# A change to a kernel

A Trainium2 kernel in Tile for eight cores. Each change is traced through the code before it is run; then its result is given, and at the end why.

## The inputs

From the reference program:

~~~python
kernel_name = 'mk_sandwich_d1_jaxref_r8_1efdc5'
~~~

The reference program's inputs, by name, type and shape, before any split over the cores:

~~~text
L0_attn_in_sequence_bwc: bfloat16 [2, 2048, 128]
L0_attn_projection_1nck: bfloat16 [1, 16, 128, 8]
L0_attn_halves: bfloat16 [16, 28]
L0_attn_diagonals_nk: bfloat16 [16, 8]
L0_attn_mixer_w: bfloat16 [128, 128]
L0_attn_mixer_b: bfloat16 [128]
L0_ffn_gate_w: bfloat16 [8, 128]
L0_ffn_beta: bfloat16 [8]
L0_ffn_gate_proj_w: bfloat16 [8, 128, 256]
L0_ffn_up_proj_w: bfloat16 [8, 128, 256]
L0_ffn_down_proj_w: bfloat16 [8, 256, 128]
L0_ffn_shared_gate_w: bfloat16 [1, 128, 256]
L0_ffn_shared_up_w: bfloat16 [1, 128, 256]
L0_ffn_shared_down_w: bfloat16 [1, 256, 128]
~~~

## The kernel

This version passes the check below.

~~~python
from contextlib import ExitStack
import ml_dtypes
import numpy as np
import concourse.bass as bass
from concourse import mybir
A = mybir.AluOpType
F = mybir.ActivationFunctionType
X = mybir.AxisListType.X
bf = mybir.dt.bfloat16
f32 = mybir.dt.float32
E = mybir.EngineType
EPS = 1e-5
KSEL = 3
CHUNKS = ((0,), (1, 2), (3,))
TIE = 1e-6
def input_shard_spec():
    return {"L0_attn_in_sequence_bwc": ("core_a", ("core_b", "hbm"), None)}
def _consts():
    mask = np.kron(np.eye(16), np.ones((8, 8))).astype(np.float32)
    sym = np.zeros((8, 8, 36), np.float32)
    iu, ju = np.triu_indices(8, 1)
    for n, (i, j) in enumerate(zip(iu, ju)):
        sym[i, j, n] = 1
        sym[j, i, n] = 1
    for d in range(8):
        sym[d, d, 28 + d] = 1
    sym = np.tile(sym.reshape(8, 288), (16, 1))
    tie = np.tile(-TIE / 2 * np.arange(8, dtype=np.float32), (128, 1))
    s3 = np.zeros((128, 2), np.float32)
    s3[:, 1] = 1
    s3[1] = (1, -1)
    return np.concatenate([mask, sym, tie, s3], 1).astype(ml_dtypes.bfloat16)
def kernel(tc, ins, outs):
    nc = tc.nc
    x = ins["L0_attn_in_sequence_bwc"]
    out = outs[0]
    c1_d = nc.inline_tensor(_consts(), name="c1")
    V, S, P, T = nc.vector, nc.scalar, nc.gpsimd, nc.tensor
    mm = T.matmul
    with ExitStack() as es:
        sb = es.enter_context(tc.sbuf_pool(name="sb", bufs=1))
        wk = es.enter_context(tc.sbuf_pool(name="wk", bufs=2))
        fw = {
            n: es.enter_context(tc.sbuf_pool(name="f" + n, bufs=b)) for n, b in (("sg", 19), ("hh", 6), ("xet", 8))
        }
        psg = es.enter_context(tc.psum_pool(name="psg", bufs=2))
        psu = es.enter_context(tc.psum_pool(name="psu", bufs=2))
        psm = es.enter_context(tc.psum_pool(name="psm", bufs=2))
        psa = es.enter_context(tc.psum_pool(name="psa", bufs=1))
        es.enter_context(tc.manual_schedule(engines={E.PE, E.DVE, E.Activation, E.SP}))
        def pst(tag, shape, dt=f32):
            pool = {"pg": psg, "pu": psu, "pm": psm, "aa": psa, "ab": psa}[tag]
            return pool.tile(shape, dt, name=tag)
        def sbt(shape, dt, name):
            return sb.tile(shape, dt, name=name)
        def bc(ap, n):
            return ap.rearrange("p (t o) -> p t o", o=1).to_broadcast([128, ap.shape[1], n])
        xs = sbt([128, 4, 128], bf, "xs")
        nc.sync.dma_start(out=xs[:, 0:3], in_=x[0, 0:384].rearrange("(p t) c -> p t c", t=3))
        nc.scalar.dma_start(out=xs[:, 3], in_=x[0, 384:512].rearrange("(a i) c -> i a c", i=2))
        q = sbt([128, 16, 8], bf, "q")
        nc.scalar.dma_start(out=q[:], in_=ins["L0_attn_projection_1nck"][0].rearrange("n c k -> c n k"))
        c1t = sbt([128, 426], bf, "c1t")
        nc.sync.dma_start(out=c1t[:], in_=c1_d[:, :])
        msk, sym, tie, s3 = c1t[:, 0:128], c1t[:, 128:416], c1t[:, 416:424], c1t[0:3, 424:426]
        hd = sbt([128, 36], bf, "hd")
        hv = ins["L0_attn_halves"][:, :].rearrange("n (o i) -> n o i", o=1).to_broadcast([16, 8, 28])
        dv = ins["L0_attn_diagonals_nk"][:, :].rearrange("n (o i) -> n o i", o=1).to_broadcast([16, 8, 8])
        nc.sync.dma_start(out=hd[:, 0:28], in_=hv)
        nc.sync.dma_start(out=hd[:, 28:36], in_=dv)
        gwt = sbt([128, 8], bf, "gwt")
        nc.sync.dma_start(out=gwt[:], in_=ins["L0_ffn_gate_w"][:, :].rearrange("e c -> c e"))
        wm = sbt([128, 128], bf, "wm")
        nc.sync.dma_start(out=wm[:], in_=ins["L0_attn_mixer_w"][:, :])
        bcol = sbt([128, 1], bf, "bcol")
        nc.sync.dma_start(out=bcol[:], in_=ins["L0_attn_mixer_b"][:].rearrange("(c o) -> c o", o=1))
        betat = sbt([128, 8], bf, "betat")
        nc.sync.dma_start(out=betat[:], in_=ins["L0_ffn_beta"][:].partition_broadcast(128))
        wg = sbt([128, 9, 256], bf, "wg")
        wu = sbt([128, 9, 256], bf, "wu")
        wd = sbt([128, 9, 2, 128], bf, "wd")
        nc.sync.dma_start(out=wg[:, 8], in_=ins["L0_ffn_shared_gate_w"][0])
        nc.sync.dma_start(out=wu[:, 8], in_=ins["L0_ffn_shared_up_w"][0])
        nc.sync.dma_start(out=wd[:, 8], in_=ins["L0_ffn_shared_down_w"][0].rearrange("(p j) h -> p j h", j=2))
        def load_experts(w, name, h):
            e = slice(h * 4, h * 4 + 4)
            pat = "e (p j) h -> p e j h" if w is wd else "e h m -> h e m"
            kw = {"j": 2} if w is wd else {}
            return nc.sync.dma_start(out=w[:, e], in_=ins[f"L0_ffn_{name}_proj_w"][e].rearrange(pat, **kw))
        load_experts(wg, "gate", 0)
        warm = sbt([128, 128], bf, "warm")
        V.memset(warm[:], 0.5)
        idf = sbt([128, 128], f32, "idf")
        V.memset(idf[:], 0.0)
        P.affine_select(
            out=idf[:], in_=idf[:], compare_op=A.not_equal, fill=1.0, base=0,
            pattern=[[-1, 128]], channel_multiplier=1,
        )
        dum = sbt([128, 2], f32, "dum")
        V.memset(dum[:], 1.0)
        epst = sbt([128, 1], f32, "epst")
        V.memset(epst[:], EPS)
        nhalf = sbt([128, 2], f32, "nhalf")
        V.memset(nhalf[:], -0.5)
        S.activation(dum[:, 0:1], dum[:, 1:2], F.Sqrt)
        pid = nc.vector.partition_id()
        base = (pid // 4) * 4
        idt = sbt([128, 128], bf, "idt")
        V.tensor_copy(idt[:], idf[:])
        idb = idt[:]
        jg = sbt([128, 144], bf, "jg")
        V.tensor_scalar(jg[:, 0:128], idf[:], -1.0 / 128, None, A.add)
        jc = jg[:, 0:128]
        def keep_warm(tile, n):
            for _ in range(n):
                mm(tile, warm[:], warm[:], start=True, stop=True)
        dt0 = pst("ab", [128, 128])
        keep_warm(dt0[:], 18)
        sall = sbt([128, 8, 8], f32, "sall")
        och = [sbt([128, len(ts), 128], bf, f"och{c}") for c, ts in enumerate(CHUNKS)]
        every = [sbt([(128, 128, 64)[c], 8, (1, 2, 2)[c], 128], bf, f"ev{c}") for c in range(3)]
        cc = es.enter_context(
            tc.collective(
                replica_groups=[list(range(8))], shared_outs=[sall[:]] + [ev[:] for ev in every], sems=4
            )
        )
        xt = sbt([128, 4, 128], bf, "xt")
        st = sbt([128, 4, 6], f32, "st")
        mv = sbt([128, 4, 2], f32, "mv")
        for h in range(2):
            px = pst("pm", [128, 2, 128], bf)
            for i in range(2):
                T.transpose(px[:, i], xs[:, 2 * h + i], idb)
            S.copy(xt[:, 2 * h : 2 * h + 2], px[:])
        keep_warm(dt0[:], 5)
        for t in range(4):
            V.bn_stats(st[:, t], xs[:, t])
        for t in range(4):
            V.bn_aggr(mv[:, t], st[:, t])
        m1, v1 = mv[:, :, 0], mv[:, :, 1]
        v1e = sbt([128, 4], f32, "v1e")
        V.tensor_scalar(v1e[:], v1, EPS, None, A.add)
        rr1 = sbt([128, 4], f32, "rr1")
        V.reciprocal(rr1[:], v1e[:])
        qf = q[:].rearrange("c n k -> c (n k)")
        pq = pst("pu", [128, 128])
        mm(pq[:], jc, qf, start=True, stop=True)
        pqt = pst("pu", [128, 128])
        mm(pqt[:], qf, jc, start=True, stop=True)
        qhl = sbt([128, 2, 128], bf, "qhl")
        S.copy(qhl[:, 0], pq[:])
        r1 = sbt([128, 4], f32, "r1")
        S.activation(r1[:], rr1[:], F.Sqrt)
        sd1 = sbt([128, 4], f32, "sd1")
        S.activation(sd1[:], v1e[:], F.Sqrt)
        V.tensor_tensor(qhl[:, 1], pq[:], qhl[:, 0], A.subtract)
        mp = sbt([128, 8, 36], bf, "mp")
        P.tensor_tensor(
            mp[:],
            sym.rearrange("p (j i) -> p j i", j=8),
            hd[:].rearrange("p (o i) -> p o i", o=1).to_broadcast([128, 8, 36]),
            A.mult,
        )
        keep_warm(dt0[:], 3)
        pz = [pst("pg", [128, 2, 128]) for _ in range(2)]
        for k in range(2):
            for t in range(4):
                mm(
                    pz[t // 2][:, t % 2], xt[:, t], qhl[:, k],
                    start=(k == 0 and t % 2 == 0), stop=(k == 1 and t % 2 == 1),
                )
        zs = sbt([128, 4, 128], bf, "zs")
        V.tensor_tensor(zs[:, 0:2], pz[0][:], bc(r1[:, 0:2], 128), A.mult)
        for i in range(2):
            S.activation(zs[:, 2 + i], pz[1][:, i], F.Copy, scale=r1[:, 2 + i : 3 + i])
        qct = sbt([128, 128], f32, "qct")
        S.copy(qct[:], pqt[:])
        sd3 = sbt([128, 4, 3], bf, "sd3")
        P.tensor_copy(sd3[:, :, 0], sd1[:])
        P.tensor_copy(sd3[:, :, 1], sd3[:, :, 0])
        P.tensor_tensor(sd3[:, :, 2], sd1[:], sd3[:, :, 0], A.subtract)
        keep_warm(dt0[:], 3)
        psd = pst("pu", [3, 4, 128], bf)
        for t in range(4):
            T.transpose(psd[:, t], sd3[:, t], idb)
        sdt = sbt([3, 4, 128], bf, "sdt")
        S.copy(sdt[:], psd[:])
        pt = pst("aa", [128, 128])
        for t in range(4):
            mm(pt[:], zs[:, t], zs[:, t], start=(t == 0), stop=(t == 3))
        keep_warm(dt0[:], 6)
        m8 = sbt([128, 8], f32, "m8")
        V.tensor_reduce(m8[:], mp[:], X, A.add)
        tm = sbt([128, 128], f32, "tm")
        V.tensor_tensor(tm[:], pt[:], msk, A.mult)
        sc = sbt([128, 8], f32, "sc")
        V.tensor_reduce(sc[:], tm[:].rearrange("p (n l) -> p l n", n=16), X, A.add)
        mbd = sbt([128, 16, 8], f32, "mbd")
        P.tensor_tensor(
            mbd[:],
            msk.rearrange("p (n l) -> p n l", n=16),
            m8[:].rearrange("p (o l) -> p o l", o=1).to_broadcast([128, 16, 8]),
            A.mult,
        )
        inc = cc.remote_dma_broadcast_einops(
            sall[:], sc[:], remote_sem=cc.sems[0], repeat="R p f -> S p R f"
        )
        cc.wait_inc(cc.sems[0], inc, acquire=[sall[:]])
        pgc = pst("pu", [128, 8])
        mm(pgc[:], jc, gwt[:], start=True, stop=True)
        S.activation(jg[:, 128:136], pgc[:], F.Copy, scale=0.5)
        V.scalar_tensor_tensor(jg[:, 136:144], pgc[:], 0.5, jg[:, 128:136], A.mult, A.subtract)
        e1 = sbt([128, 4], f32, "e1")
        P.tensor_scalar(e1[:], v1e[:], EPS, None, A.mult)
        bt = sbt([128, 8], f32, "bt")
        V.scalar_tensor_tensor(bt[:], betat[:], 0.5, tie, A.mult, A.add)
        pqm = pst("pu", [128, 128])
        mm(pqm[:], mbd[:].rearrange("p n l -> p (n l)"), qct[:], start=True, stop=True)
        keep_warm(dt0[:], 5)
        qmt = sbt([128, 128], f32, "qmt")
        S.copy(qmt[:], pqm[:])
        pw = pst("pu", [128, 136])
        mm(pw[:], wm[:], jg[:, 0:136], start=True, stop=False)
        mm(pw[:, 128:136], wm[:], jg[:, 136:144], start=False, stop=True)
        wma = sbt([128, 136], f32, "wma")
        S.copy(wma[:], pw[:])
        pb = pst("pu", [3, 136])
        s3f = sbt([3, 2], f32, "s3f")
        P.tensor_copy(s3f[:], s3)
        bh = sbt([3, 136], bf, "bh")
        b3c = bcol[:].to_broadcast([128, 3])
        mm(pb[:], b3c, jg[:, 0:136], start=True, stop=False)
        mm(pb[:, 128:136], b3c, jg[:, 136:144], start=False, stop=True)
        keep_warm(dt0[:], 3)
        S.copy(bh[:], pb[:])
        pxg = pst("pg", [128, 4, 8])
        for t in range(4):
            for k in range(2):
                mm(
                    pxg[:, t], xt[:, t], jg[:, 128 + 8 * k : 136 + 8 * k],
                    start=(t == 0 and k == 0), stop=(t == 3 and k == 1),
                )
        xg = sbt([128, 4, 8], f32, "xg")
        S.copy(xg[:], pxg[:])
        ssum = sbt([128, 8], f32, "ssum")
        ssum_i = V.tensor_reduce(ssum[:], sall[:, bass.ds(base, 4), :].rearrange("p r l -> p l r"), X, A.add)
        for h in range(2):
            for w, name in ((wg, "gate"), (wu, "up"), (wd, "down")):
                if w is wg and h == 0:
                    continue
                tc.add_manual_dep(
                    load_experts(w, name, h).ins,
                    ssum_i.ins.name,
                    mybir.DependencyInfo(mybir.DependencyClass.Sync, mybir.DependencyReason.DATA),
                    reason="exchange first",
                )
        sbd = sbt([128, 16, 8], f32, "sbd")
        V.tensor_tensor(
            sbd[:],
            msk.rearrange("p (n l) -> p n l", n=16),
            ssum[:].rearrange("p (o l) -> p o l", o=1).to_broadcast([128, 16, 8]),
            A.mult,
        )
        bs = sbt([3, 136], f32, "bs")
        V.tensor_scalar(bs[:], bh[:], s3f[:, 1:2], None, A.mult)
        b3 = sbt([3, 136], bf, "b3")
        V.scalar_tensor_tensor(b3[:], pb[:], s3f[:, 0:1], bs[:], A.mult, A.add)
        pv = pst("pm", [128, 136])
        mm(pv[:], sbd[:].rearrange("p n l -> p (n l)"), wma[:], start=True, stop=True)
        vv = sbt([128, 136], f32, "vv")
        S.copy(vv[:], pv[:])
        keep_warm(dt0[:], 5)
        pw2 = pst("pm", [128, 136])
        mm(pw2[:], qmt[:], vv[:], start=True, stop=True)
        w2 = sbt([128, 2, 136], bf, "w2")
        S.copy(w2[:, 0], pw2[:])
        V.tensor_tensor(w2[:, 1], pw2[:], w2[:, 0], A.subtract)
        pu_ = [pst(g, [128, 128]) for g in ("pg", "pu", "aa", "ab")]
        pug = pst("pm", [128, 4, 8])
        for t in range(4):
            mm(pu_[t][:], sdt[:, t], b3[:, 0:128], start=True, stop=False)
        for t in range(4):
            mm(pug[:, t], sdt[:, t], b3[:, 128:136], start=(t == 0), stop=False)
        for t in range(4):
            mm(pu_[t][:], xt[:, t], w2[:, 0, 0:128], start=False, stop=False)
        for t in range(4):
            mm(pu_[t][:], xt[:, t], w2[:, 1, 0:128], start=False, stop=True)
        for t in range(4):
            for k in range(2):
                mm(pug[:, t], xt[:, t], w2[:, k, 128:136], start=False, stop=(t == 3 and k == 1))
        dt1 = pst("pu", [128, 128])
        keep_warm(dt1[:], 42)
        ss = sbt([128, 4], f32, "ss")
        c2 = sbt([128, 4], f32, "c2")
        for t in range(4):
            ja = wk.tile([128, 128], f32, name="ja")
            S.activation(ja[:], pu_[t][:], F.Square, accum_out=ss[:, t : t + 1])
        for t in (2, 3, 0, 1):
            jb = wk.tile([128, 128], f32, name="jb")
            V.scalar_tensor_tensor(
                jb[:], pu_[t][:], 1.0 / 64, xs[:, t], A.mult, A.mult, accum_out=c2[:, t : t + 1]
            )
        t4 = {n: sbt([128, 4], f32, n) for n in ("a4", "ra", "g1", "g2", "p4", "v3", "rv", "r2", "r3")}
        r4s = {n: sbt([128, 4, 8], f32, n) for n in ("lg", "lh", "lr", "lb", "mx", "sel", "th")}
        r2, r3 = t4["r2"], t4["r3"]
        y1 = sbt([128, 4, 128], f32, "y1")
        x2 = sbt([128, 4, 128], bf, "x2")
        def make_y1(t):
            V.scalar_tensor_tensor(y1[:, t], pu_[t][:], r2[:, t : t + 1], xs[:, t], A.mult, A.add)
        V.scalar_tensor_tensor(t4["a4"][:], ss[:], 1.0 / 128, e1[:], A.mult, A.add)
        V.reciprocal(t4["ra"][:], t4["a4"][:])
        S.activation(r2[:], t4["ra"][:], F.Sqrt)
        V.scalar_tensor_tensor(t4["g1"][:], ss[:], 1.0 / 128, t4["ra"][:], A.mult, A.mult)
        V.tensor_tensor(t4["g2"][:], t4["g1"][:], v1e[:], A.add)
        V.tensor_tensor(t4["p4"][:], c2[:], r2[:], A.mult)
        V.tensor_tensor(r4s["lh"][:], pug[:], bc(r2[:], 8), A.mult)
        V.tensor_tensor(t4["v3"][:], t4["p4"][:], t4["g2"][:], A.add)
        V.tensor_tensor(r4s["lg"][:], r4s["lh"][:], xg[:], A.add)
        V.reciprocal(t4["rv"][:], t4["v3"][:])
        S.activation(r3[:], t4["rv"][:], F.Sqrt)
        S.activation(dum[:, 0:1], dum[:, 1:2], F.Silu)
        def make_x2(eng, t):
            eng.tensor_scalar(x2[:, t], y1[:, t], m1[:, t : t + 1], r3[:, t : t + 1], A.subtract, A.mult)
        xb = [None] * 3
        def make_xb(c):
            ts = CHUNKS[c]
            pxt = pst("pm", [128, len(ts), 128], bf)
            for i, t in enumerate(ts):
                T.transpose(pxt[:, i], x2[:, t], idb)
            if c == 0:
                keep_warm(dt1[:], 9)
            xb[c] = sbt([128, len(ts), 128], bf, f"xb{c}")
            V.tensor_copy(xb[c][:], pxt[:])
        cw = sbt([128, 4, 8], bf, "cw")
        make_y1(0)
        V.tensor_tensor(r4s["lr"][:], r4s["lg"][:], bc(r3[:], 8), A.mult)
        S.activation(r4s["th"][:], r4s["lr"][:], F.Tanh)
        make_x2(V, 0)
        V.tensor_tensor(
            r4s["lb"][:], r4s["lr"][:], bt[:].rearrange("p (o e) -> p o e", o=1).to_broadcast([128, 4, 8]), A.add
        )
        for t in range(4):
            V.max(r4s["mx"][:, t], r4s["lb"][:, t])
        make_xb(0)
        V.tensor_tensor(r4s["sel"][:], r4s["lb"][:], r4s["mx"][:, :, 1:2].to_broadcast([128, 4, 8]), A.is_ge)
        V.scalar_tensor_tensor(cw[:], r4s["th"][:], 1.0, r4s["sel"][:], A.add, A.mult)
        singles = [(e,) for e in (8, 0, 1, 2, 3, 4, 5, 6, 7)]
        steps = [(0, es_) for es_ in ((8,), (0, 1), (2, 3), (4, 5), (6, 7))]
        steps += [(1, es_) for es_ in singles]
        steps += [(2, es_) for es_ in ((8, 0), (1, 2), (3, 4), (5, 6), (7,))]
        NS = len(steps)
        first = {c: min(n for n in range(NS) if steps[n][0] == c) for c in range(3)}
        last = {c: max(n for n in range(NS) if steps[n][0] == c) for c in range(3)}
        sgs, pus, xes, hhs = {}, {}, {}, {}
        acc = [None] * 3
        ct = sbt([8, 4, 128], bf, "ct")
        cbc = sbt([128, 8, 4, 128], bf, "cbc")
        def new(n, tile):
            c, es_ = steps[n]
            w = len(es_) * 2 * len(CHUNKS[c]) * 128
            return tile[:, 0:w].rearrange("p (k j t q) -> p k j t q", k=len(es_), j=2, t=len(CHUNKS[c]))
        def project(n, tag, w, rhs):
            pt_ = new(n, pst(tag, [128, 512]))
            for k, e in enumerate(steps[n][1]):
                for j in range(2):
                    mm(pt_[:, k, j], w[:, e, j::2], rhs[k], start=True, stop=True)
            return pt_
        def gate(n):
            c, es_ = steps[n]
            pg = project(n, "pg", wg, [xb[c][:]] * len(es_))
            sgs[n] = new(n, fw["sg"].tile([128, 512], bf, name="sg"))
            S.activation(sgs[n], pg, F.Silu)
        def up(n):
            pus[n] = project(n, "pu", wu, xes[n])
        def hidden(n):
            hhs[n] = new(n, fw["hh"].tile([128, 512], bf, name="hh"))
            V.tensor_tensor(hhs[n], sgs[n], pus[n], A.mult)
        def by_pe(n):
            return n < NS and steps[n][0] == 0 and 0 < n <= KSEL
        def scaled(n):
            c, es_ = steps[n]
            t0, nt = CHUNKS[c][0], len(CHUNKS[c])
            xes[n] = [xb[c][:]] * len(es_)
            routed = [e for e in es_ if e != 8]
            if not routed:
                return
            e0, ne = routed[0], len(routed)
            xet = fw["xet"].tile([128, ne, nt, 128], bf, name="xet")
            xin = xb[c][:].rearrange("p (o t) q -> p o t q", o=1).to_broadcast([128, ne, nt, 128])
            if by_pe(n):
                ps = pst("pm", [128, ne, nt, 128])
                for k, e in enumerate(routed):
                    mm(
                        ps[:, k], idt[0:8, e : e + 1].to_broadcast([8, 128]), ct[:, t0 : t0 + nt],
                        start=True, stop=True,
                    )
                V.tensor_tensor(xet[:], ps[:], xin, A.mult)
            else:
                P.tensor_tensor(xet[:], xin, cbc[:, e0 : e0 + ne, t0 : t0 + nt], A.mult)
            for k, e in enumerate(es_):
                if e != 8:
                    xes[n][k] = xet[:, e - e0]
        def spread(e, ts):
            nc.sync.dma_start(
                out=cbc[:, e, ts],
                in_=ct[e : e + 1, ts].rearrange("o (z t) q -> o z t q", z=1).to_broadcast(
                    [1, 128, ts.stop - ts.start, 128]
                ),
            )
        def down(n):
            c, es_ = steps[n]
            if n == first[c]:
                acc[c] = pst(("aa", "ab", "aa")[c], [128, len(CHUNKS[c]), 128])
            for i in range(len(CHUNKS[c])):
                for k, e in enumerate(es_):
                    for j in range(2):
                        mm(
                            acc[c][:, i],
                            hhs[n][:, k, j, i],
                            wd[:, e, j],
                            start=(n == first[c] and i == 0 and k == 0 and j == 0),
                            stop=(n == last[c] and i == len(CHUNKS[c]) - 1 and k == len(es_) - 1 and j == 1),
                        )
        s4 = sbt([128, 4, 6], f32, "s4")
        v4 = sbt([128, 4, 2], f32, "v4")
        fc = sbt([128, 4, 128], f32, "fc")
        r4 = sbt([128, 4], f32, "r4")
        nm = sbt([128, 4], f32, "nm")
        ve = sbt([128, 4], f32, "ve")
        def stats(c):
            for i, t in enumerate(CHUNKS[c]):
                V.bn_stats(s4[:, t], acc[c][:, i])
            for t in CHUNKS[c]:
                V.bn_aggr(v4[:, t], s4[:, t])
        def norm_head(c):
            ts = slice(CHUNKS[c][0], CHUNKS[c][-1] + 1)
            P.tensor_scalar(ve[:, ts], v4[:, ts, 1], EPS, None, A.add)
            P.tensor_tensor(r4[:, ts], ve[:, ts], nhalf[:, 0 : len(CHUNKS[c])], A.pow)
            P.tensor_scalar(nm[:, ts], v4[:, ts, 0], -1.0, None, A.mult)
            P.tensor_tensor(nm[:, ts], nm[:, ts], r4[:, ts], A.mult)
        def norm_tail(c):
            for i, t in enumerate(CHUNKS[c]):
                S.activation(
                    fc[:, t], acc[c][:, i], F.Identity, bias=nm[:, t : t + 1], scale=r4[:, t : t + 1]
                )
                P.tensor_tensor(och[c][:, i], fc[:, t], y1[:, t], A.add)
        out8 = out[:, :, :].rearrange("b (r n) h -> (b r) n h", r=4)
        def send(c):
            if c < 2:
                inc = cc.remote_dma_broadcast_einops(
                    every[c][:].rearrange("p r t h -> p r (t h)"),
                    och[c][:].rearrange("p t h -> p (t h)"),
                    remote_sem=cc.sems[1 + c],
                    repeat="R p f -> S p R f",
                )
            else:
                inc = 0
                for i in range(2):
                    inc += cc.remote_dma_broadcast_einops(
                        every[c][:, :, i],
                        och[c][64 * i : 64 * i + 64, 0],
                        remote_sem=cc.sems[1 + c],
                        repeat="R p f -> S p R f",
                    )
            cc.wait_inc(cc.sems[1 + c], inc, acquire=[every[c][:]])
            if c < 2:
                o = out8[:, 0:384].rearrange("r (p t) h -> p r t h", t=3)[:, :, CHUNKS[c][0] : CHUNKS[c][-1] + 1]
            else:
                o = out8[:, 384:512].rearrange("r (a i) h -> a r i h", i=2)
            nc.sync.dma_start(out=o, in_=every[c][:])
        LA = 4
        scaled(0)
        gate(0)
        up(0)
        gate(1)
        pc = pst("pm", [8, 4, 128], bf)
        for t in range(4):
            T.transpose(pc[:, t], cw[:, t], idb)
        make_y1(1)
        make_x2(P, 1)
        make_y1(2)
        make_x2(P, 2)
        gate(2)
        V.tensor_scalar(ct[:, 0], pc[:, 0], 0.5, None, A.mult)
        scaled(1)
        gate(3)
        hidden(0)
        V.tensor_scalar(ct[:, 1:4], pc[:, 1:4], 0.5, None, A.mult)
        for e in (6, 7):
            spread(e, slice(0, 1))
        for e in range(8):
            spread(e, slice(1, 4))
        make_y1(3)
        make_x2(P, 3)
        done_scaled = 1
        for n in range(NS):
            if n == 1:
                make_xb(1)
            if n == 8:
                make_xb(2)
            if n + LA < NS:
                gate(n + LA)
            if by_pe(n + 2):
                scaled(n + 2)
                done_scaled = n + 2
            if n >= 2:
                while done_scaled < min(n + 4, NS - 1):
                    done_scaled += 1
                    scaled(done_scaled)
            if n == last[0] + 2:
                stats(0)
                norm_head(0)
            if n == last[0] + 5:
                norm_tail(0)
                send(0)
            if n == last[1] + 2:
                stats(1)
                norm_head(1)
            if n == last[1] + 4:
                norm_tail(1)
                send(1)
            if n + 1 < NS:
                up(n + 1)
                hidden(n + 1)
            if n == NS - 2:
                S.activation(dum[:, 0:1], dum[:, 1:2], F.Sqrt)
            if n >= 1:
                down(n - 1)
        down(NS - 1)
        stats(2)
        S.activation(r4[:, 3:4], v4[:, 3, 1:2], F.Sqrt, bias=epst[:])
        V.tensor_scalar(fc[:, 3], acc[2][:, 0], v4[:, 3, 0:1], None, A.subtract)
        V.reciprocal(r4[:, 3:4], r4[:, 3:4])
        V.scalar_tensor_tensor(och[2][:, 0], fc[:, 3], r4[:, 3:4], y1[:, 3], A.mult, A.add)
        send(2)
~~~

## The check

Each version is built for the chip and then run in the instruction-level simulator with its race detector on. The run must end, and the outputs must be finite and agree with the reference within bounds. A version can fail by a data race, a semaphore race, a deadlock, NaN or inf, wrong values, a read of memory that it has not written, or a refusal by the build. The simulator fills memory that was never written with NaN and refuses most reads of bytes that still belong to an earlier tile. Tile gives a tile its slot at its first write; tiles of one tag take their slots in the order in which the code first writes them, while other ready work may be reordered; a deadlock over slots is found when the kernel is built.

## Change 1, to the kernel above

~~~diff
--- before.py
+++ after.py
@@ -3,6 +3,8 @@
 import numpy as np
 import concourse.bass as bass
 from concourse import mybir
+from concourse.libnrt import PhysicalAddress, get_dma_mask_from_physical
+from concourse.replica_groups import logical_to_physical_core_id
 A = mybir.AluOpType
 F = mybir.ActivationFunctionType
 X = mybir.AxisListType.X
@@ -446,23 +448,27 @@
                 P.tensor_tensor(och[c][:, i], fc[:, t], y1[:, t], A.add)
         out8 = out[:, :, :].rearrange("b (r n) h -> (b r) n h", r=4)
         def send(c):
-            if c < 2:
-                inc = cc.remote_dma_broadcast_einops(
-                    every[c][:].rearrange("p r t h -> p r (t h)"),
-                    och[c][:].rearrange("p t h -> p (t h)"),
-                    remote_sem=cc.sems[1 + c],
-                    repeat="R p f -> S p R f",
-                )
-            else:
-                inc = 0
-                for i in range(2):
-                    inc += cc.remote_dma_broadcast_einops(
-                        every[c][:, :, i],
-                        och[c][64 * i : 64 * i + 64, 0],
-                        remote_sem=cc.sems[1 + c],
-                        repeat="R p f -> S p R f",
+            sem = cc.sems[1 + c]
+            for arm in tc.SwitchCoreId([E.Pool], n=128):
+                r = arm.logical % 8
+                phys = [
+                    logical_to_physical_core_id(arm.logical - r + k, arm.node_id_4, trn_type="TRN2") for k in range(8)
+                ]
+                masks = [get_dma_mask_from_physical(p, phys[0]) for p in phys]
+                home = PhysicalAddress.from_phys(phys[0], node_id=arm.node_id_4)
+                if c < 2:
+                    pairs = [
+                        (every[c][:, r].rearrange("p t h -> p (t h)"), och[c][:].rearrange("p t h -> p (t h)"))
+                    ]
+                else:
+                    pairs = [(every[c][:, r, i], och[c][64 * i : 64 * i + 64, 0]) for i in range(2)]
+                for dst, src in pairs:
+                    cc.remote_dma(
+                        dst, src, remote_sem=sem, pid=home.pnc, routing_id=home.rid, dma_engine_mask=masks[r]
                     )
-            cc.wait_inc(cc.sems[1 + c], inc, acquire=[every[c][:]])
+                if r == 0:
+                    total = sum(bin(m).count("1") for m in masks) * len(pairs)
+                    cc.wait_inc(sem, total, acquire=[every[c][:]])
             if c < 2:
                 o = out8[:, 0:384].rearrange("r (p t) h -> p r t h", t=3)[:, :, CHUNKS[c][0] : CHUNKS[c][-1] + 1]
             else:
~~~

### Trace

1. The diff, hunk by hunk.
   - Imports: `PhysicalAddress`, `get_dma_mask_from_physical` and `logical_to_physical_core_id` are added. No buffer is touched.
   - `send(c)`, head: `sem = cc.sems[1 + c]`, then a switch on the core id for the Pool engine with 128 arms.
   - `send(c)`, transfers: the three broadcasts into `every[c]` (one for c=0, one for c=1, two for c=2) become point-to-point `cc.remote_dma` calls. The destination is `every[c][:, r]` and the source is `och[c]`.
   - `send(c)`, wait: `cc.wait_inc(..., acquire=[every[c][:]])` moves under `if r == 0`, with a hand-made total.
   - Unchanged after the hunk: `o = ...` and `nc.sync.dma_start(out=o, in_=every[c][:])`. No PSUM bank or pool tag changes.

2. Shapes of the new operands.
   - For c=0, `every[0]` is [128, 8, 1, 128] bf16. `every[0][:, r]` is [128, 1, 128], rearranged to [128, 128]. `och[0]` is [128, 1, 128], also rearranged to [128, 128].
   - For c=1, `every[1]` is [128, 8, 2, 128]. The slice flattens to [128, 256], and `och[1]` flattens to [128, 256].
   - For c=2, `every[2]` is [64, 8, 2, 128]. `every[2][:, r, i]` is [64, 128]. `och[2][64*i : 64*i+64, 0]` is [64, 128] for i=0 and i=1.
   - All pairs match in size and dtype. Both sides are SBUF, which DMA may reach, and dim 0 alone steps partitions. No shape is refused on these lines.

3. Arms by hand, with `arm.logical` as L and `r = L % 8`.
   - L=0: r=0. `phys` covers logical cores 0 to 7, home is core 0, and the destination is slot 0 on core 0 itself.
   - L=5: r=5. L-r+k again covers 0 to 7, home is core 0, and the destination is slot 5 on core 0.
   - L=127: r=7. `phys` covers 120 to 127 and home is 120, destination slot 7.
   - In a run of eight cores starting at logical 0, every arm that runs therefore targets core 0. In the old form the `S` axis of `repeat="R p f -> S p R f"` delivered every core's piece to all eight receivers.

4. Could two senders overwrite each other in core 0's buffer? Sender r writes only index r of axis 1, and the eight values of r are distinct. For c=2, i=0 and i=1 select different entries of axis 2. The bytes are disjoint, so the slice index `r` settles this question.

5. Does core 0's count balance?
   - The expected value is `sum(bin(m).count("1") for m in masks) * len(pairs)`: all eight masks, times 1 for c<2 and times 2 for c=2.
   - Each sender r issues `len(pairs)` transfers with `masks[r]`, computed from `phys[r]` to `phys[0]`. Core 0's list of masks uses the same function and arguments.
   - If each engine in the mask posts one increment, the arrivals equal the total. The Trainium skill states, for DMA engines, that each participating engine posts a +1 ordered after that engine's data, so the full total means landed data. How `remote_dma` counts beyond that is not printed.
   - Each send uses its own semaphore, `cc.sems[1]`, `[2]` or `[3]`. An earlier send cannot fill a later one's count. `sems=4` covers indices 0 to 3.

6. Is `och` ready before the transfers? `norm_tail(c)` writes `och[0]` and `och[1]` on Pool, and `V.scalar_tensor_tensor` writes `och[2][:, 0]`. The remote transfers read those tiles through tracked accesses, so ordering is derived from the same tile. Each source also has all its elements written: t=0 for c=0, i=0 and 1 for c=1, t=3 for c=2.

7. Is a hang possible on cores 1 to 7? Their arms contain no wait on `cc.sems[1..3]`, and nothing increments those semaphores there. They run past. On core 0 the wait is met once all eight senders' transfers have landed, and no sender waits for anything that core 0 does behind that wait. No cycle appears.

8. Who writes `every[c]` on cores 1 to 7 before the last read?
   - The tiles are made by `every = [sbt(...)]`. They are never memset.
   - Their only writers are the remote transfers. Step 3 shows that every transfer goes to `home`, that is, core 0. On core 3, for instance, no slot 0 to 7 of `every[0]` receives any byte, not even its own, because slot 3 is written on core 0.
   - The read `nc.sync.dma_start(out=o, in_=every[c][:])` stands outside both the arms and the `if r == 0`. It therefore runs on all eight cores.
   - For c=0 it moves 128 × 8 × 128 bf16 elements, 256 KiB, all unwritten on seven cores. The same holds for c=1 (512 KiB) and c=2 (256 KiB).

9. Could those bytes hold earlier values? The pool `sb` has `bufs=1`, and the names `ev0`, `ev1`, `ev2` are each used once for the whole kernel. Nothing earlier lived in them, so there is no stale-tile refusal. The fill for never-written memory is NaN, and the plain DMA copies NaN into `out`.

10. Does anything later repair `out` on those cores? `send(2)` ends the kernel, and the three output patterns cover tokens 0:384 (t=0, then t=1 and 2) and 384:512. Together they are the whole of `out`. Cores 1 to 7 therefore end with an output made entirely of NaN. Which cores' outputs are compared is not printed. If only core 0 were read, step 5 would leave a correct result there.

11. Remaining places: space does not grow, and the new code lives on Pool only. Whether the builder accepts a 128-arm switch with a wait in only 16 of its arms rests on unseen lines.

12. Weighing. Slots, shapes and the count on core 0 close. The certain fact on every schedule is that seven cores store an `every` that nobody wrote. The fill rule makes that NaN in their `out`. The read is its origin, but the fill gives NaN rather than a refusal, so the forecast is a failure by NaN in the outputs. The chance of a pass rests on the comparison being confined to core 0.

Verdict before the run: it produces NaN or inf (chance of passing: 30 in 100).

### Result

The version read memory that it had not written, or went out of bounds.

~~~text
concourse.bass_interp.WorkerFailure: Worker process crashed during simulation: 2 (exit code 1), 3 (exit code 1), 4 (exit code 1), 5 (exit code 1), 6 (exit code 1), 7 (exit code 1), 8 (exit code 1)
Worker 2 raised RuntimeError: Attempt to read data for sbuf tensor ev0_191 (id: 28) accessed memory that's uninitialized
(The other workers' errors are in this exception's `raised`, and on stderr.)
~~~

## Trying a fix

Step 8 found it: every `cc.remote_dma` goes to `home`, yet all eight cores store `every[c]`. `ev0_191` in the message is `every[0]`, first read by `send(0)`. Workers 2 to 8 are likely cores 1 to 7. Every core needs all slices and its own count, in all three sends.

~~~diff
--- before.py
+++ after.py
@@ -455,6 +455,6 @@
                     logical_to_physical_core_id(arm.logical - r + k, arm.node_id_4, trn_type="TRN2") for k in range(8)
                 ]
-                masks = [get_dma_mask_from_physical(p, phys[0]) for p in phys]
-                home = PhysicalAddress.from_phys(phys[0], node_id=arm.node_id_4)
+                masks = [get_dma_mask_from_physical(p, phys[r]) for p in phys]
+                peers = [PhysicalAddress.from_phys(p, node_id=arm.node_id_4) for p in phys]
                 if c < 2:
                     pairs = [
@@ -464,10 +464,11 @@
                     pairs = [(every[c][:, r, i], och[c][64 * i : 64 * i + 64, 0]) for i in range(2)]
                 for dst, src in pairs:
-                    cc.remote_dma(
-                        dst, src, remote_sem=sem, pid=home.pnc, routing_id=home.rid, dma_engine_mask=masks[r]
-                    )
-                if r == 0:
-                    total = sum(bin(m).count("1") for m in masks) * len(pairs)
-                    cc.wait_inc(sem, total, acquire=[every[c][:]])
+                    for k, peer in enumerate(peers):
+                        cc.remote_dma(
+                            dst, src, remote_sem=sem, pid=peer.pnc, routing_id=peer.rid,
+                            dma_engine_mask=get_dma_mask_from_physical(phys[r], phys[k]),
+                        )
+                total = sum(bin(m).count("1") for m in masks) * len(pairs)
+                cc.wait_inc(sem, total, acquire=[every[c][:]])
             if c < 2:
                 o = out8[:, 0:384].rearrange("r (p t) h -> p r t h", t=3)[:, :, CHUNKS[c][0] : CHUNKS[c][-1] + 1]
~~~

Each core now receives slices 0 to 7 of every[c], and its total sums the masks of exactly the eight senders that target it, times one or two pairs. The unchanged store after the join waits for that count. The risks are eight times as many transfers in 128 arms, a mask or routing rule for pairs away from core 0, and totals that differ between arms. The point-to-point form stays, so a pass is more likely than not. Chance of passing: 72 in 100.

The patched version passed the check.

The run confirms that sends to all eight cores, each with its own count, satisfy the unchanged store; the patched version was not run on a chip. The patch cures the fault. It gives up the single destination but keeps the point-to-point calls and explicit masks. All three sends share the patched code, so no other place needs mending. The worker numbering was a guess, marked likely. Totals that differ between arms are no risk in themselves: the store after the join waits for the largest of them, and the join pads the other arms up to it.

## Why change 1 failed

The simulator refuses a plain DMA's read of SBUF that nothing has written. A count gives no protection on a core that receives no data: a dependent after the join waits for the largest count over the arms, and the join pads the other arms up to it. In the original kernel the broadcast filled all eight slots on every core.

On a chip the seven cores would store leftover SBUF bytes in `out`. Whether that harms the result depends on whether `out` is per core or shared, which is not printed (not run).

The trace in hindsight. The cause was right, but its form was not: a refused read, not NaN. Step 8 decided it.

- Step 12, "the fill gives NaN rather than a refusal": the message is a refusal.
- Step 9, "the plain DMA copies NaN into `out`": that DMA's read was refused.
- Step 10, "end with an output made entirely of NaN": the workers stopped at the read.
- Step 7, "nothing increments those semaphores there": the join pads the count. Here `cc.wait_inc` only declares; it is the store, the reader of `every[c]`, that waits.
- Step 12, "The chance of a pass rests on the comparison being confined to core 0": the refused read ends the run before any output is compared, so the choice of compared cores could not save it.
- Step 1, "three broadcasts": its own counts, one, one and two, add up to four.

The patched version keeps the formula of `total`, and core 0 keeps its masks and count, so its pass supports steps 5 and 6 in the simulator. It fills all eight cores, so it leaves step 10's question of which outputs are compared open. On step 11, change 1 itself reached the simulation, so the builder accepts the 128-arm switch with a count announced in only 16 of its arms; the patched version shows that it also accepts one in every arm. Steps 5, 6 and 11 rested partly on lines not printed.

To carry over. When a broadcast is replaced by sends to one core, check that on every core that later reads the receive buffer something still writes the bytes that are read. A count announced in one arm does not show that the other cores hold data.
